# A change to a kernel

A Trainium2 kernel in raw Bass. Each change is traced through the code before it is run; then its result is given, and at the end why.

## The inputs

The reference program's inputs, by name, type and shape:

~~~text
L0_attn_x: float32 [8, 256, 128]
L0_attn_norm_w: float32 [128]
L0_attn_Wq: float32 [128, 128]
L0_attn_bq: float32 [128]
L0_attn_Wk: float32 [128, 128]
L0_attn_bk: float32 [128]
L0_attn_Wv: float32 [128, 128]
L0_attn_bv: float32 [128]
L0_attn_Wo: float32 [128, 128]
L0_attn_bo: float32 [128]
L0_ffn_w_gate: float32 [128, 8]
L0_ffn_b_gate: float32 [8]
L0_ffn_W1: float32 [8, 128, 512]
L0_ffn_b1: float32 [8, 512]
L0_ffn_W2: float32 [8, 512, 128]
L0_ffn_b2: float32 [8, 128]
~~~

## The kernel

This version passes the check below. Parts that the changes do not touch are left out, as marked.

~~~python
from contextlib import ExitStack
import numpy as np
import concourse.bass as bass
from concourse import mybir
F32 = mybir.dt.float32
BF16 = mybir.dt.bfloat16
I32 = mybir.dt.int32
U32 = mybir.dt.uint32
ALU = mybir.AluOpType
ACT = mybir.ActivationFunctionType
AX = mybir.AxisListType
P = 128
D = 128
B, T = 8, 256
NT = B * T // P
NQ = NT // 4
NE, HID = 8, 512
HC = HID // P
NS = NT + NE - 1
WCOLS = HID + HC + D
ECOLS = WCOLS + HC * D
SPL = 3
RING = 12
OUT = 6
WRING = 3
NTOK = NT * P
CAP = NTOK + P
RW = 2 * D + 2
ID, PR = 2 * D, 2 * D + 1
REGIONS = NE * CAP
GATE = ([(0, 4, 0, 2, 0), (4, 8, 1, 3, 0), (8, 12, 0, 4, 0), (12, 16, 1, 4, 4 * NE)],
        [(0, 4, 0, 0, 0), (4, 8, 1, 0, 4 * NE), (8, 12, 0, 0, 0), (12, 14, 2, 4, 0), (14, 16, 3, 2, 0)])
CHUNK = ([(0, 4, 1, 2, 6), (4, 8, 2, 3, 7), (8, 16, 4, 4, 6)],
         [(0, 8, 2, 0, 1), (8, 12, 3, 0, 1), (12, 14, 4, 4, 5), (14, 16, 5, 2, 4)])
CNT_BANK = (2, 3)
MID_UNITS = [(0, 2), (2, 4), (4, 8), (8, 12), (12, 16)]
NU = len(MID_UNITS)
V_BANK = (6, 7, 6, 7, 7)
QK_BANK = (2, 4, 2, 4, 2)
MID_DVE = (1, 1, 4, 2, 2)
RES_AT = [(0, 1), (0, 3), (1, 1)]
LATE_UNITS = [(0, 4), (4, 8), (8, 12), (12, 14), (14, 16)]
NH, HD = 16, 8
NPAIR = NH // 2
BLK = 6
JROWS = BLK * HD
SROWS = 2 * JROWS
MROW = SROWS
KROWS = MROW + 3
NEG1_PAIR = -1082081408
LN_EPS, RMS_EPS = 1e-5, 1e-6
NEG = -1e30
SCALE = 1.0 / float(np.sqrt(np.float32(HD)))
C_ID, C_UP, C_MS, C_ONE, C_J, C_REV, C_BASE, C_PADR = 0, 128, 256, 384, 512, 528, 536, 544
C_T = C_PADR + NE
C_ROW = C_T + NS
C_IDS = C_ROW + NS
C_PAD = C_IDS + NT
C_END = C_PAD + 1
# ... lines 60 to 75 left out
def build(nc, x_in, wqkvo, cols_in, rows_in, w_gate, experts_in, const_in, out):
    ctx = ExitStack()
    with ctx:
        def sb(name, shape, dt=F32):
            return ctx.enter_context(nc.sbuf_tensor(name, shape, dt))
        def sem(name):
            return ctx.enter_context(nc.semaphore(name))
        def sems(name, n):
            return [sem(f"{name}{i}") for i in range(n)]
        bank = [ctx.enter_context(nc.psum_tensor(f"bank{i}", [P, 512], F32)) for i in range(8)]
# ... lines 86 to 136 left out
        padi = sb("padi", [P, NE], I32)
        zero = sb("zero", [P, D])
        low = sb("low", [P, P])
        xs_sb = sb("xs_sb", [P, RING, RW])
# ... lines 141 to 143 left out
        yb = sb("yb", [P, 2, D])
        ys_sb = sb("ys_sb", [P, OUT, D])
        res = sb("res", [P, 2, D])
        xnT = sb("xnT", [P, 2, 4 * P])
# ... lines 148 to 163 left out
        disp_d = [nc.dram_tensor(f"disp_d{f}", [REGIONS + 1, RW], F32, kind="Internal").ap() for f in range(2)]
        x_d = nc.dram_tensor("x_d", [NTOK, D], F32, kind="Internal").ap()
        sp_d = nc.dram_tensor("sp_d", [B * 2 * BLK * P, T], BF16, kind="Internal").ap()
# ... lines 167 to 170 left out
        zero_s = sem("zero_set")
# ... lines 172 to 211 left out
        e_yc = sems("out_scaled", 2)
        e_st = sems("out_scattered", OUT)
        x_ld = sems("x_reloaded", NQ)
        w_nw = sem("weights_scaled")
# ... lines 216 to 249 left out
        def need(eng, s, n):
            if not isinstance(n, int) or n > 0:
                eng.wait_ge(s, n)
        def loaded(engine, ap, top):
            _, values = nc.values_load_multi_w_load_instructions(
                ap, engines=[engine], min_val=0, max_val=top,
                skip_runtime_bounds_check_because="the table's arithmetic keeps it in range")
            return values
        def scattered(f, k, n):
            return 16 * (f * len(range(k, NS, OUT)) + n)
        def units(n):
            return ([(4 * q, 4 * q + 4) for q in range(NQ)], MID_UNITS, LATE_UNITS)[n]
        def width(q):
            return (MID_UNITS[q][1] - MID_UNITS[q][0]) * P
        def unit_of(b):
            n = next(n for n, (t0, t1) in enumerate(MID_UNITS) if t0 <= 2 * b < t1)
            return n, slice((2 * b - MID_UNITS[n][0]) * P, (2 * b + 2 - MID_UNITS[n][0]) * P)
        MM_BANK = dict(skip_group_check=True)
# ... lines 268 to 270 left out
        def _(sp):
# ... lines 272 to 279 left out
            def tok_view(dram, q):
                return dram[4 * q * P:4 * (q + 1) * P, :].rearrange("(t p) d -> p t d", p=P)
            def pad_rows(f, experts_):
                sp.wait_ge(pad_s, 2)
                sp.wait_ge(r_pad, f + 1)
                for e, r in zip(experts_, loaded(mybir.EngineType.SP, padi[0:1, experts_.start:experts_.stop],
                                                 REGIONS + 1 - P)):
                    sp.dma_start(disp_d[f][bass.ds(r, P), :], pad[:, :]).then_inc(d_pad[f], 16)
            def tile_loads(f):
                sp.wait_ge(r_row, f + 1)
                rows_ = loaded(mybir.EngineType.SP, rowi[0:1, 0:4], REGIONS + 1 - P)
                sp.wait_ge(d_tok[f], 16 * NT)
                sp.wait_ge(d_pad[f], 16 * NE)
                for t in range(NS):
                    if t >= RING:
                        sp.wait_ge(e_st[(t - RING) % OUT], scattered(f, (t - RING) % OUT, (t - RING) // OUT + 1))
                    sp.dma_start(xs_sb[:, t % RING, :], disp_d[f][bass.ds(rows_[t % 4], P), :]
                                 ).then_inc(e_xs[t % RING], 16)
                    if t % 4 == 3:
                        rows_ = loaded(mybir.EngineType.SP, rowi[0:1, t + 1:min(t + 5, NS)], REGIONS + 1 - P)
            def all_scattered(f):
                for k in range(OUT):
                    sp.wait_ge(e_st[k], scattered(f, k, len(range(k, NS, OUT))))
            def split_stores(*seqs):
                for b in seqs:
                    q, toks = unit_of(b)
                    sp.wait_ge(q_cp, q + 1)
                    sp.wait_ge(q_spl, q + 1)
                    for t, first, last in ((0, spl[:, q % SPL, 0:1, 0, toks].broadcast_to((P, 3, T)),
                                            spl[:, q % SPL, 1:4, 0, toks]),
                                           (1, spl[:, q % SPL, 1:4, 1, toks], spl[:, q % SPL, 0:3, 1, toks])):
                        dst = sp_d[(2 * b + t) * t_rows:(2 * b + t + 1) * t_rows, :].rearrange(
                            "(c r) n -> r c n", c=BLK)
                        sp.dma_start(dst[:, 0:3, :], first).then_inc(q_std[b], 16)
                        sp.dma_start(dst[:, 3:6, :], last).then_inc(q_std[b], 16)
            def stack_load(b, k, half):
                r0 = b * (2 * t_rows)
                if half == 0:
                    sp.wait_ge(q_std[b], 64)
                need(sp, a_st, 12 * (b - 2) + 6 * half + 6)
                for j in range(2):
                    rows_j = slice(JROWS * j, JROWS * (j + 1))
                    for t, buf in ((0, qz[k][rows_j, half, j, :, :]),
                                   (1, ks[k][rows_j, 4 * half:4 * half + 4, :])):
                        src = sp_d[bass.ds(r0 + t * t_rows, t_rows), :].rearrange("(c g r) n -> c g (r n)", c=BLK, g=4)
                        sp.dma_start(buf, src[:, 2 * half + j, :]).then_inc(a_stk[k][half], 16)
            def max_rows(b, k, half):
                sp.wait_ge(a_mtc, 2 * b + half + 1)
                sp.dma_start(qz[k][MROW:MROW + 3, half, :, :, :].rearrange("s j i n -> s (j i n)"), mT[:, half, :]
                             ).then_inc(a_m[half], 16)
            tile_loads(0)
            all_scattered(0)
            for q in range(NQ):
                sp.dma_start(x[:, 4 * q:4 * q + 4, :], tok_view(x_d, q)).then_inc(x_ld[q], 16)
            sp.wait_ge(static_s, 6)
            split_stores(0, 1)
            stack_load(0, 0, 0)
            stack_load(0, 0, 1)
            stack_load(1, 1, 0)
            max_rows(0, 0, 0)
            stack_load(1, 1, 1)
            split_stores(2)
            stores = {(0, 0): (3,), (0, 1): (4,), (1, 1): (5,), (2, 1): (6,), (3, 1): (7,)}
            for b in range(B):
                for half in range(2):
                    if half == 0:
                        max_rows(b, b % 2, 1)
                    elif b + 1 < B:
                        max_rows(b + 1, (b + 1) % 2, 0)
                    split_stores(*stores.get((b, half), ()))
                    if b + 2 < B:
                        stack_load(b + 2, b % 2, half)
            pad_rows(1, range(0, NE // 2))
            tile_loads(1)
            all_scattered(1)
        @block.gpsimd
        def _(pool):
            pool.memset(mhalf[:, :], -0.5).then_inc(zero_s, 1)
            pool.memset(zero[:, :], 0.0).then_inc(zero_s, 1)
            pool.memset(pad[:, :], 0.0).then_inc(pad_s, 1)
            def stack_fill(k):
                pool.memset(qz[k][:, :, :, :, :].rearrange("p h j i n -> p (h j i n)").bitcast(F32), 0.0
                            ).then_inc(static_s, 1)
                pool.memset(ks[k][:, :, :].rearrange("p g n -> p (g n)").bitcast(I32), NEG1_PAIR
                            ).then_inc(static_s, 1)
            def ln_scale(n, q):
                t0, t1 = units(n)[q]
                ts = slice(t0, t1)
                mul, add = (1.0 + RMS_EPS, RMS_EPS * LN_EPS) if n == 1 else (1.0, LN_EPS)
                pool.wait_ge(ln_mv[n], q + 1)
                pool.tensor_scalar(vs[:, ts], mv[:, ts, 1], mul, add, ALU.mult, ALU.add).then_inc(ln_vs[n], 1)
                pool.wait_ge(ln_vs[n], q + 1)
                pool.tensor_tensor(rs[:, ts], vs[:, ts], mhalf[:, 0:t1 - t0], ALU.pow
                                   ).then_inc(ln_rs[n], 1)
            def dispatch(f, c, tiles):
                pool.wait_ge(r_pr[f], c + 1)
                pool.wait_ge(r_slot[f], c + 1)
                for t in tiles:
                    pool.indirect_dma_start(disp_d[f][:, :], bass.IndirectOffsetOnAxis(ap=slot[:, t:t + 1], axis=0),
                                            row[:, t, :], None).then_inc(d_tok[f], 16)
            def expert_tiles(f):
                target = out if f else x_d
                for t in range(NS):
                    pool.wait_ge(e_yc[f], t + 1)
                    pool.indirect_dma_start(
                        target[:, :],
                        bass.IndirectOffsetOnAxis(ap=xs_sb[:, t % RING, ID:ID + 1].bitcast(U32), axis=0),
                        ys_sb[:, t % OUT, :], None, bounds_check=NTOK - 1, oob_is_err=False
                        ).then_inc(e_st[t % OUT], 16)
            stack_fill(0)
            pool.wait_ge(zero_s, 2)
            for q in range(NQ):
                ln_scale(0, q)
            pool.memset(low[:, :], 3e38).then_inc(low_s, 1)
            pool.wait_ge(low_s, 1)
            pool.affine_select(out=low[:, :], in_=low[:, :], pattern=[[1, P]], compare_op=ALU.is_ge, fill=0.0,
                               base=0, channel_multiplier=-1).then_inc(low_s, 1)
            pool.wait_ge(ids_s, 1)
            for c, (t0, t1, _, _, _) in enumerate(CHUNK[0]):
                dispatch(0, c, range(t0, t1))
            stack_fill(1)
            pool.memset(va[:, :, :, :, :], 0.0).then_inc(static_s, 1)
            pool.wait_ge(static_s, 5)
            pool.memset(va[:, :, :, :, HD:HD + 1], 1.0).then_inc(static_s, 1)
            expert_tiles(0)
            def residual(b, op):
                tiles = bass.ds(2 * b, 2)
                bc = lambda row: row.unsqueeze(1).broadcast_to((P, 2, D))
                if op or not isinstance(b, int) or b > 0:
                    pool.wait_ge(q_res, 3 * b + op)
                if op == 0:
                    i1 = pool.tensor_tensor(res[:, :, :], xn[:, tiles, :], bc(norm_w), ALU.mult)
                elif op == 1:
                    i1 = pool.tensor_tensor(res[:, :, :], res[:, :, :], bc(bo), ALU.add)
                else:
                    i1 = pool.tensor_tensor(x[:, tiles, :], x[:, tiles, :], res[:, :, :], ALU.add)
                i1.then_inc(q_res, 1)
            for q in range(NU):
                ln_scale(1, q)
            pool.wait_ge(ln_xn[1], NU)
            pool.wait_ge(ln_xa[1], NU - 1)
            def max_split(b, half):
                n = 2 * b + half
                pool.wait_ge(a_mx, 6 * n + 6)
                need(pool, a_mt, n - 1)
                z_ = zero[:, 0:16].rearrange("p (q h) -> p q h", q=2)
                m_ = mh[:, half, :, :, :].rearrange("p q j h -> p q (j h)")
                r_, s_ = mr[:, half, :, :], mb[:, half, :, :, :]
                pool.tensor_tensor(s_[:, :, 0, :], m_, z_, ALU.add).then_inc(a_mch, 1)
                pool.wait_ge(a_mch, 4 * n + 1)
                pool.tensor_tensor(r_, m_, s_[:, :, 0, :], ALU.subtract).then_inc(a_mch, 1)
                pool.wait_ge(a_mch, 4 * n + 2)
                pool.tensor_tensor(s_[:, :, 1, :], r_, z_, ALU.add).then_inc(a_mch, 1)
                pool.wait_ge(a_mch, 4 * n + 3)
                pool.tensor_tensor(r_, r_, s_[:, :, 1, :], ALU.subtract).then_inc(a_mch, 1)
                pool.wait_ge(a_mch, 4 * n + 4)
                pool.tensor_tensor(s_[:, :, 2, :], r_, z_, ALU.add).then_inc(a_mb, 1)
            def mask(b, half, pp, late):
                pool.wait_ge(a_e, 12 * b + 6 * half + 3 * pp + 2 + late)
                n = 2 * pp + late
                need(pool, a_pm, 8 * b + 4 * half + n - 3)
                if not isinstance(b, int):
                    pool.tensor_tensor(turn[:, n:n + 1], zero[:, 0:1], zero[:, 0:1], ALU.add)
                if late:
                    p_ = pT[:, 3 * pp + 2, :].rearrange("p (h n) -> p h n", h=4)
                else:
                    p_ = pT[:, 3 * pp:3 * pp + 2, :].rearrange("p u (j n) -> p (u j) n", j=2)[:, :, 0:P]
                pool.affine_select(out=p_, in_=p_, pattern=[[0, 4], [1, P]], compare_op=ALU.is_ge, fill=0.0,
                                   base=0, channel_multiplier=-1).then_inc(a_pm, 1)
            def step(b, half, more=True):
                if half == 0:
                    max_split(b, 1)
                elif more:
                    max_split(b + 1, 0)
                for n in range(4 if more or half == 0 else 2):
                    mask(b, half, n // 2, n % 2)
                    if isinstance(b, int) and b >= 6:
                        if b == 6 and n > 0:
                            residual(6 + half, n - 1)
                    elif (half, n) in RES_AT:
                        residual(b, RES_AT.index((half, n)))
                    if isinstance(b, int) and b >= 5 and (half, n) == (0, 1):
                        ln_scale(2, b - 5)
            max_split(0, 0)
            for half in range(2):
                step(0, half)
            with pool.Fori(0, 2) as i:
                for k in range(2):
                    for half in range(2):
                        step(2 * i + 1 + k, half)
            for b in (5, 6, 7):
                for half in range(2):
                    step(b, half, more=b < 7)
            dispatch(1, 0, range(0, 3))
            ln_scale(2, 3)
            dispatch(1, 0, range(3, 8))
            dispatch(1, 1, range(8, 9))
            ln_scale(2, 4)
            dispatch(1, 1, range(9, 12))
            dispatch(1, 2, range(12, 14))
            dispatch(1, 3, range(14, 16))
            expert_tiles(1)
        @block.scalar
        def _(act):
            def ln_apply(n, q, tiles=None):
                act.wait_ge(ln_nb[n], q + 1)
                t0, t1 = units(n)[q]
                for t in tiles or range(t0 + (2, MID_DVE[q], q == 4)[n], t1):
                    i1 = act.activation(xn[:, t, :], x[:, t, :], ACT.Identity, bias=nb[:, t:t + 1],
                                        scale=rs[:, t:t + 1])
                if not tiles or t == t1 - 1:
                    i1.then_inc(ln_xa[n], 1)
            def gate_copy(f, g):
                t0, t1, tb, _, _ = GATE[f][g]
                act.wait_ge(g_T[f], g + 1)
                if g >= 2:
                    act.wait_ge(g_lg[f], g - 1)
                act.copy(gT[:, g % 2, 0:(t1 - t0) * P], bank[tb][:, 0:(t1 - t0) * P]).then_inc(g_Tc[f], 1)
            def route_exp(f, c):
                t0, t1 = CHUNK[f][c][0:2]
                act.wait_ge(r_sh[f], c + 1)
                act.activation(ex[:, t0:t1, :], sh[:, t0:t1, :], ACT.Exp).then_inc(r_ex[f], 1)
            def pad_rows(f, experts_):
                act.wait_ge(pad_s, 2)
                act.wait_ge(r_pad, f + 1)
                for e0 in range(experts_.start, experts_.stop, 4):
                    for r in loaded(mybir.EngineType.Activation, padi[0:1, e0:e0 + 4], REGIONS + 1 - P):
                        act.dma_start(disp_d[f][bass.ds(r, P), :], pad[:, :]).then_inc(d_pad[f], 16)
            def expert_tiles(f):
                def copy_T(t, par):
                    act.wait_ge(e_T[f], t + 1)
                    need(act, e_h[f], t - 1)
                    act.copy(xsT[:, par, :], bank[par][:, 0:P]).then_inc(e_Tc[f], 1)
                def relu(t, par, k):
                    act.wait_ge(e_h[f], t + 1)
                    need(act, e_y[f], t - 1)
                    for c in range(2):
                        mm = act.activation(hT[:, par, c, :], bank[2 + 2 * par][:, c * P:(c + 1) * P], ACT.Relu,
                                            bias=ew[:, k, HID + c:HID + c + 1])
                    mm.then_inc(e_ha[f], 1)
                def step(t, k, do_T=True, do_h=True):
                    if do_T:
                        copy_T(t + 2, k % 2)
                    if do_h:
                        relu(t + 1, (k + 1) % 2, (k + 1) % WRING)
                copy_T(0, 0)
                copy_T(1, 1)
                relu(0, 0, 0)
                for t in range(NS):
                    step(t, t, do_T=t + 2 < NS, do_h=t + 1 < NS)
            act.dma_start(wg[:, :], w_gate).then_inc(gate_s, 16)
            act.dma_start(b_gate[:, :], rows_in[3 * D:3 * D + NE].partition_broadcast(P)).then_inc(gate_s, 16)
            act.dma_start(cst[:, :], const_in).then_inc(cst_s, 16)
            ln_apply(0, 0)
            gate_copy(0, 0)
            act.wait_ge(cst_s, 16)
            act.copy(cb[:, :], cst[:, 0:C_J]).then_inc(cb_s, 1)
            ln_apply(0, 1)
            gate_copy(0, 1)
            route_exp(0, 0)
            ln_apply(0, 2)
            ln_apply(0, 3)
            gate_copy(0, 2)
            gate_copy(0, 3)
            route_exp(0, 1)
            route_exp(0, 2)
            pad_rows(0, range(NE))
            expert_tiles(0)
            act.wait_ge(attw_s, 48)
            def quad_copy(q):
                act.wait_ge(q_T, q + 1)
                need(act, q_v, q - 1)
                act.copy(xnT[:, q % 2, 0:width(q)], bank[q % 2][:, 0:width(q)]).then_inc(q_Tc, 1)
            def quad_split1(q):
                act.wait_ge(q_qk, q + 1)
                if q >= SPL:
                    t0, t1 = MID_UNITS[q - SPL]
                    for b in range(t0 // 2, t1 // 2):
                        act.wait_ge(q_std[b], 64)
                for t in range(2):
                    mm = act.activation(spl[:, q % SPL, 0, t, 0:width(q)],
                                        bank[QK_BANK[q] + t][:, 0:width(q)], ACT.Identity,
                                        bias=cols[:, t:t + 1])
                mm.then_inc(q_s1, 1)
            def quad_split2(q):
                act.wait_ge(q_r, q + 1)
                act.copy(spl[:, q % SPL, 1, :, 0:width(q)], qkr[:, q % 2, :, 0:width(q)]).then_inc(q_s2, 1)
            def quad_repeat(q):
                w = width(q)
                act.wait_ge(q_s1, q + 1)
                act.copy(spl[:, q % SPL, 2, 1, 0:w], spl[:, q % SPL, 0, 1, 0:w])
                act.wait_ge(q_s2, q + 1)
                act.copy(spl[:, q % SPL, 2, 0, 0:w], spl[:, q % SPL, 1, 0, 0:w]).then_inc(q_cp, 1)
            ln_apply(1, 0)
            quad_copy(0)
            ln_apply(1, 1)
            quad_copy(1)
            quad_split1(0)
            quad_split1(1)
            quad_split2(0)
            quad_repeat(0)
            quad_copy(2)
            quad_split2(1)
            quad_repeat(1)
            ln_apply(1, 3)
            quad_copy(3)
            quad_split1(2)
            ln_apply(1, 4)
            quad_split2(2)
            quad_repeat(2)
            quad_copy(4)
            quad_split1(3)
            quad_split1(4)
            def exp_unit(b, half, u):
                n = 12 * b + 6 * half + u
                act.wait_ge(a_st, n + 1)
                need(act, a_pv, 2 * (2 * b + half - 1) + 1 + u // 3
                     if not isinstance(b, int) or 2 * b + half > 0 else 0)
                act.activation(pT[:, u, :], bank[2 + u % 2][:, :], ACT.Exp, scale=SCALE
                               ).then_inc(a_e, 1)
            def max_copy(b, half):
                act.wait_ge(a_mt, 2 * b + half + 1)
                need(act, a_m[half], 16 * b)
                act.copy(mT[:, half, :], bank[6][0:24, 0:P].bitcast(BF16)).then_inc(a_mtc, 1)
            def out_copy(b, half):
                act.wait_ge(a_pv, 2 * (2 * b + half) + 2)
                need(act, a_oT, 2 * b)
                act.copy(oT[half][:, :, :], bank[4 + half][:, :].rearrange("p (g n) -> p g n", g=2)
                         ).then_inc(a_ot, 1)
            def step(b, half, more, first=False):
                for u in range(6):
                    exp_unit(b, half, u)
                    if u == 2:
                        if half == 0:
                            max_copy(b, 1)
                        elif more:
                            max_copy(b + 1, 0)
                    if u == 3 and not (first and half == 0):
                        out_copy(b if half else b - 1, 1 - half)
                    if u == 3 and half == 1 and not first:
                        act.wait_ge(a_aT, b)
                        act.copy(anT[:, :], bank[7][:, 0:T]).then_inc(a_aTc, 1)
                    if isinstance(b, int) and b in (5, 6) and (half, u) in LATE_APPLY:
                        t = LATE_APPLY.index((half, u)) + 4 * (b - 5)
                        ln_apply(2, b - 5, tiles=[t])
                    if not more:
                        if (half, u) == (1, 0):
                            route_exp(1, 0)
                        if (half, u) == (1, 2):
                            gate_copy(1, 2)
                        if (half, u) == (1, 5):
                            route_exp(1, 1)
            LATE_APPLY = [(1, 0), (1, 1), (1, 4), (1, 5)]
            max_copy(0, 0)
            quad_split2(3)
            quad_repeat(3)
            step(0, 0, True, first=True)
            quad_split2(4)
            quad_repeat(4)
            step(0, 1, True, first=True)
            with act.Fori(0, 2) as i:
                for k in range(2):
                    for half in range(2):
                        step(2 * i + 1 + k, half, True)
            for b in (5, 6, 7):
                for half in range(2):
                    step(b, half, b < 7)
            out_copy(7, 1)
            gate_copy(1, 3)
            act.wait_ge(a_aT, B)
            act.copy(anT[:, :], bank[7][:, 0:T]).then_inc(a_aTc, 1)
            route_exp(1, 2)
            ln_apply(2, 4)
            gate_copy(1, 4)
            route_exp(1, 3)
            pad_rows(1, range(NE // 2, NE))
            expert_tiles(1)
        @block.vector
        def _(dve):
            def ln_stats(n, q):
                t0, t1 = units(n)[q]
                if n == 0:
                    dve.wait_ge(x_in_s[q], 16)
                elif n == 1:
                    dve.wait_ge(x_ld[t0 // 4], 16)
                else:
                    dve.wait_ge(a_x, t1 // 2)
                for t in range(t0, t1):
                    i1 = dve.bn_stats(st6[:, t, :], x[:, t, :])
                i1.then_inc(ln_st[n], 1)
                dve.wait_ge(ln_st[n], q + 1)
                for t in range(t0, t1):
                    i1 = dve.bn_aggr(mv[:, t, :], st6[:, t, :])
                i1.then_inc(ln_mv[n], 1)
            def ln_bias(n, q):
                t0, t1 = units(n)[q]
                ts = slice(t0, t1)
                dve.wait_ge(ln_rs[n], q + 1)
                dve.scalar_tensor_tensor(nb[:, ts], mv[:, ts, 0], -1.0, rs[:, ts], ALU.mult, ALU.mult
                                         ).then_inc(ln_nb[n], 1)
            def ln_apply(n, q):
                t0, t1 = units(n)[q]
                dve.wait_ge(ln_rs[n], q + 1)
                mine = (2, MID_DVE[q % NU], (0, 0, 4, 2, 1)[q % NU])[n]
                for t in range(t0, t0 + mine):
                    i1 = dve.tensor_scalar(xn[:, t, :], x[:, t, :], mv[:, t, 0:1], rs[:, t:t + 1],
                                           ALU.subtract, ALU.mult)
                i1.then_inc(ln_xn[n], 1)
            def gate_copy(f, g):
                t0, t1, tb, _, _ = GATE[f][g]
                dve.wait_ge(g_T[f], g + 1)
                if g >= 2:
                    dve.wait_ge(g_lg[f], g - 1)
                dve.tensor_copy(gT[:, g % 2, 0:(t1 - t0) * P], bank[tb][:, 0:(t1 - t0) * P]).then_inc(g_Tc[f], 1)
            chained = [0, 0]
            def chain(f, ins):
                chained[f] += 1
                ins.then_inc(r_ch[f], 1)
                dve.wait_ge(r_ch[f], chained[f])
# ... lines 699 to 725 left out
            def route_prob(f, c):
                ts = slice(*CHUNK[f][c][0:2])
                dve.wait_ge(r_ex[f], c + 1)
                chain(f, dve.tensor_reduce(den[:, ts], ex[:, ts, :], AX.X, ALU.add))
                chain(f, dve.reciprocal(mx[:, ts], den[:, ts]))
                dve.tensor_scalar(row[:, ts, PR], mx[:, ts], 0.5, None, ALU.mult).then_inc(r_pr[f], 1)
            def route_slot(f, c):
                t0, t1, _, _, rb = CHUNK[f][c]
                n, ts = t1 - t0, slice(t0, t1)
                dve.wait_ge(r_rk[f], c + 1)
                by_tile = [v_[:, NE * t0:NE * t1].rearrange("p (e t) -> p t e", e=NE) for v_ in (incl, onehot)]
                dve.tensor_tensor(slotm[:, ts, :], bank[rb][:, 0:NE].unsqueeze(1).broadcast_to((P, n, NE)),
                                  by_tile[0], ALU.add).then_inc(r_sm[f], 1)
                dve.wait_ge(r_sm[f], c + 1)
                chain(f, dve.tensor_tensor(slotm[:, ts, :], slotm[:, ts, :], by_tile[1], ALU.mult))
                chain(f, dve.tensor_reduce(slotf[:, ts], slotm[:, ts, :], AX.X, ALU.add))
                dve.scalar_tensor_tensor(slot[:, ts], best[:, ts], -float(CAP), slotf[:, ts], ALU.mult, ALU.add
                                         ).then_inc(r_slot[f], 1)
            def pad_table(f):
                dve.wait_ge(r_cnt, f + 1)
                dve.tensor_tensor(padi[:, :], bank[CNT_BANK[f]][:, 0:NE], cst[:, C_PADR:C_PADR + NE], ALU.add
                                  ).then_inc(r_pad, 1)
# ... lines 748 to 767 left out
            def expert_tiles(f):
                def relu(t, par, k):
                    dve.wait_ge(e_h[f], t + 1)
                    need(dve, e_y[f], t - 1)
                    for c in range(2, HC):
                        i1 = dve.tensor_scalar(hT[:, par, c, :], bank[3 + 2 * par][:, (c - 2) * P:(c - 1) * P],
                                               ew[:, k, HID + c:HID + c + 1], 0.0,
                                               ALU.add, ALU.max)
                    i1.then_inc(e_hd[f], 1)
                def weights(t, k):
                    need(dve, e_yb[f], t - WRING + 1)
                    dve.tensor_scalar(ew[:, k, :],
                                      experts[:, bass.ds(te_[t % 4], 1), 0:WCOLS].rearrange("p a c -> p (a c)"),
                                      1.0, None, ALU.mult).then_inc(e_w[f], 1)
                def bias(t):
                    dve.wait_ge(e_y[f], t + 1)
                    need(dve, e_yc[f], t - 1)
                    dve.tensor_tensor(yb[:, t % 2, :], bank[6 + t % 2][:, 0:D],
                                      ew[:, t % WRING, HID + HC:WCOLS], ALU.add).then_inc(e_yb[f], 1)
                def scale(t):
                    dve.wait_ge(e_yb[f], t + 1)
                    need(dve, e_st[t % OUT], scattered(f, t % OUT, t // OUT))
                    k = t % RING
                    dve.scalar_tensor_tensor(ys_sb[:, t % OUT, :], yb[:, t % 2, :], xs_sb[:, k, PR:PR + 1],
                                             xs_sb[:, k, D:2 * D], ALU.mult, ALU.add).then_inc(e_yc[f], 1)
                dve.wait_ge(r_te, f + 1)
                te_ = list(loaded(mybir.EngineType.DVE, te[0:1, 0:4], NE - 1))
                dve.wait_ge(e_all, 16 * NE)
                for t in range(WRING):
                    weights(t, t)
                relu(0, 0, 0)
                for t in range(NS):
                    if t + 1 < NS:
                        relu(t + 1, (t + 1) % 2, (t + 1) % WRING)
                    bias(t)
                    if 0 < t < NS - 1:
                        scale(t - 1)
                    if t + WRING < NS:
                        if (t + WRING) % 4 == 0:
                            te_ = loaded(mybir.EngineType.DVE, te[0:1, t + WRING:min(t + WRING + 4, NS)], NE - 1)
                        weights(t + WRING, t % WRING)
                    if t >= NS - 2:
                        scale(t)
# ... lines 811 to 848 left out
            def quad_rest(q):
                par, w = q % 2, width(q)
                dve.wait_ge(q_s1, q + 1)
                need(dve, q_spl, q - 1)
                for t in range(2):
                    i1 = dve.scalar_tensor_tensor(qkr[:, par, t, 0:w], bank[QK_BANK[q] + t][:, 0:w],
                                                  cols[:, t:t + 1], spl[:, q % SPL, 0, t, 0:w],
                                                  ALU.add, ALU.subtract)
                i1.then_inc(q_r, 1)
            def quad_vbias(q):
                t0, t1 = MID_UNITS[q]
                dve.wait_ge(q_v, q + 1)
                dve.tensor_tensor(v[:, t0:t1, :], bank[V_BANK[q]][:, 0:width(q)].rearrange("p (t d) -> p t d", d=D),
                                  bv.unsqueeze(1).broadcast_to((P, t1 - t0, D)), ALU.add).then_inc(q_vc, 1)
            def quad_split3(q):
                w = width(q)
                dve.wait_ge(q_s2, q + 1)
                dve.tensor_tensor(spl[:, q % SPL, 3, :, 0:w], qkr[:, q % 2, :, 0:w], spl[:, q % SPL, 1, :, 0:w],
                                  ALU.subtract).then_inc(q_spl, 1)
# ... lines 868 to 880 left out
            def ln_out(q):
                ln_bias(1, q)
                ln_apply(1, q)
# ... lines 884 to 902 left out
            def v_spread(b, k):
                need(dve, a_pv, 4 * (b - 1))
                dve.tensor_scalar(va[:, k, :, :, 0:HD], v[:, bass.ds(2 * b, 2), :].rearrange(
                    "p t (h d) -> p t h d", h=NH), 1.0, None, ALU.mult).then_inc(a_va, 1)
            def normalise(b, qt):
                dve.wait_ge(a_oT, 2 * b + qt + 1)
                o = bank[7 - qt][:, :].rearrange("p (g j c) -> p g j c", g=NPAIR, j=2)
                dve.reciprocal(rl[:, qt, :, :], o[:, :, :, HD]).then_inc(a_rl, 1)
                dve.wait_ge(a_rl, 2 * b + qt + 1)
                dve.tensor_tensor(an[:, qt, :].rearrange("p (j g d) -> p g j d", j=2, g=NPAIR), o[:, :, :, 0:HD],
                                  rl[:, qt, :, :].unsqueeze(3).broadcast_to((P, NPAIR, 2, HD)), ALU.mult
                                  ).then_inc(a_an, 1)
            def add_out(b):
                dve.wait_ge(a_wo, b + 1)
                dve.wait_ge(q_res, 3 * b + 3)
                dve.tensor_tensor(x[:, bass.ds(2 * b, 2), :],
                                  bank[7][:, 0:2 * D].rearrange("p (t d) -> p t d", t=2),
                                  x[:, bass.ds(2 * b, 2), :], ALU.add).then_inc(a_x, 1)
# ... lines 921 to 969 left out
            def late_stats(q):
                t0, t1 = units(2)[q]
                dve.wait_ge(a_x, t1 // 2)
                for t in range(t0, t1):
                    i1 = dve.bn_stats(st6[:, t, :], x[:, t, :])
                i1.then_inc(ln_st[2], 2)
                dve.wait_ge(ln_st[2], 2 * q + 2)
                for t in range(t0, t1):
                    i1 = dve.bn_aggr(mv[:, t, :], st6[:, t, :])
                i1.then_inc(ln_mv[2], 1)
            def last_mask(n):
                u0 = 3 if n == 2 else 5
                dve.wait_ge(low_s, 2)
                dve.wait_ge(a_e, 12 * (B - 1) + 6 + n + 3)
                dve.wait_ge(a_pm, 8 * (B - 1) + 4 + n)
                if n == 3:
                    p_ = pT[:, u0, :].rearrange("p (h n) -> p h n", h=4)
                else:
                    p_ = pT[:, u0:u0 + 2, :].rearrange("p u (j n) -> p (u j) n", j=2)[:, :, 0:P]
                dve.tensor_tensor(p_, p_, low[:, :].unsqueeze(1).broadcast_to((P, 4, P)), ALU.min
                                  ).then_inc(a_pm, 1)
# ... lines 991 to 1025 left out
        def _(pe):
            def idle_work(b, n):
                for _ in range(n):
                    pe.matmul(bank[b][:, 0:P], zero[:, :], zero[:, :], start=True, stop=True)
            def all_dispatched(f):
                pe.wait_ge(d_tok[f], 16 * NT)
                pe.wait_ge(d_pad[f], 16 * NE)
# ... lines 1033 to 1053 left out
            def logits(f, g):
                t0, t1, _, lb, col = GATE[f][g]
                pe.wait_ge(g_Tc[f], g + 1)
                for t in range(t0, t1):
                    c0 = col + (t - t0) * NE
                    mm = pe.matmul(bank[lb][:, c0:c0 + NE], gT[:, g % 2, (t - t0) * P:(t - t0 + 1) * P], wg[:, :],
                                   start=True, stop=True)
                mm.then_inc(g_lg[f], 1)
            def ranks(f, c):
                rb = CHUNK[f][c][4]
                if c == 0:
                    pe.wait_ge(mask_s, 2)
                need(pe, r_cum[f], c)
                if c == 1 and f == 1:
                    pe.wait_ge(r_sm[1], 1)
                if c == 2 and f == 0:
                    pe.wait_ge(r_sm[0], 1)
                pe.matmul(bank[rb][:, 0:NE], cb[:, C_ONE:C_ONE + P], cum[:, c, :], start=True, stop=False)
                pe.wait_ge(r_oh[f], c + 1)
                pe.matmul(bank[rb][:, 0:NE], cb[:, C_UP:C_UP + P], sum_e[:, c, :], start=False, stop=True
                          ).then_inc(r_rk[f], 1)
            def counts(f):
                n = len(CHUNK[f])
                pe.wait_ge(r_cum[f], n)
                pe.matmul(bank[CNT_BANK[f]][:, 0:NE], cb[:, C_ONE:C_ONE + P], cum[:, n, :], start=True, stop=True
                          ).then_inc(r_cnt, 1)
            def expert_tiles(f):
                def turn(t):
                    k = t % RING
                    pe.wait_ge(e_xs[k], 16 * (f * len(range(k, NS, RING)) + t // RING + 1))
                    need(pe, e_Tc[f], t - 1)
                    pe.transpose(bank[k % 2][:, 0:P], xs_sb[:, k, 0:D], ident).then_inc(e_T[f], 1)
                def hidden(t, i, k):
                    pe.wait_ge(e_Tc[f], t + 1)
                    pe.wait_ge(e_w[f], t + 1)
                    need(pe, e_ha[f], t - 1)
                    need(pe, e_hd[f], t - 1)
                    for c in range(HC):
                        mm = pe.matmul(bank[2 + 2 * (k % 2) + c // 2][:, (c % 2) * P:(c % 2 + 1) * P],
                                       ew[:, k % WRING, c * P:(c + 1) * P], xsT[:, k % 2, :], start=True, stop=True)
                    mm.then_inc(e_h[f], 1)
                def output(t, k):
                    e = te_[t % 4]
                    pe.wait_ge(e_ha[f], t + 1)
                    pe.wait_ge(e_hd[f], t + 1)
                    need(pe, e_yb[f], t - 1)
                    for c in range(HC):
                        w2 = experts[:, bass.ds(e, 1), WCOLS + c * D:WCOLS + (c + 1) * D]
                        mm = pe.matmul(bank[6 + k % 2][:, 0:D], hT[:, k % 2, c, :],
                                       w2.rearrange("p a c -> p (a c)"), start=(c == 0), stop=(c == HC - 1))
                    mm.then_inc(e_y[f], 1)
                turn(0)
                turn(1)
                hidden(0, 0, 0)
                te_ = loaded(mybir.EngineType.PE, te[0:1, 0:4], NE - 1)
                for t in range(NS):
                    if t + 2 < NS:
                        turn(t + 2)
                    if t + 1 < NS:
                        hidden(t + 1, 0, t + 1)
                    output(t, t)
                    if t % 4 == 3:
                        te_ = loaded(mybir.EngineType.PE, te[0:1, t + 1:min(t + 5, NS)], NE - 1)
            gate_turn(0, 0)
            pe.wait_ge(gate_s, 32)
            logits(0, 0)
            gate_turn(0, 1)
            pe.wait_ge(cb_s, 1)
            ranks(0, 0)
            logits(0, 1)
            gate_turn(0, 2)
            gate_turn(0, 3)
            logits(0, 2)
            ranks(0, 1)
            logits(0, 3)
            ranks(0, 2)
            counts(0)
            pe.wait_ge(r_row, 1)
            idle_work(5, 35)
            all_dispatched(0)
            idle_work(5, 9)
            expert_tiles(0)
            idle_work(5, 22)
            for k in range(OUT):
                pe.wait_ge(e_st[k], scattered(0, k, len(range(k, NS, OUT))))
            idle_work(5, 22)
            pe.wait_ge(w_nw, 1)
            def quad_turn(q):
                t0, t1 = MID_UNITS[q]
                pe.wait_ge(ln_xn[1], q + 1)
                pe.wait_ge(ln_xa[1], (1, 2, 2, 3, 4)[q])
                need(pe, q_Tc, q - 1)
                for t in range(t0, t1):
                    mm = pe.transpose(bank[q % 2][:, (t - t0) * P:(t - t0 + 1) * P], xn[:, t, :], ident)
                mm.then_inc(q_T, 1)
            def quad_qk(q, parts=(0, 1)):
                pe.wait_ge(q_Tc, q + 1)
                need(pe, q_r, q - 1)
                for t in parts:
                    mm = pe.matmul(bank[QK_BANK[q] + t][:, 0:width(q)], wt[:, t, :], xnT[:, q % 2, 0:width(q)],
                                   start=True, stop=True)
                if parts[-1] == 1:
                    mm.then_inc(q_qk, 1)
            def quad_v(q):
                need(pe, q_vc, q if q == 4 else q - 1)
                for t in range(MID_UNITS[q][1] - MID_UNITS[q][0]):
                    mm = pe.matmul(bank[V_BANK[q]][:, t * D:(t + 1) * D], xnT[:, q % 2, t * P:(t + 1) * P],
                                   wt[:, 2, :], start=True, stop=True)
                mm.then_inc(q_v, 1)
            quad_turn(0)
            quad_turn(1)
            quad_qk(0)
            quad_qk(1)
            quad_v(0)
            quad_turn(2)
            quad_v(1)
            quad_qk(2)
            quad_turn(3)
            quad_v(2)
            quad_qk(3)
            quad_turn(4)
            maskS = cb[:, C_MS:C_MS + P]
            def scores_q(b, bh, k, half, u):
                pp, w = divmod(u, 3)
                if u == 0:
                    pe.wait_ge(a_stk[k][half], 64 * (bh + 1))
                need(pe, a_mx, 12 * b + 6 * half + u - 1)
                o = bank[u % 2]
                if w < 2:
                    pair = 4 * half + 2 * pp + w
                    ov = o[:, :].rearrange("p (j n) -> p j n", j=2)
                    pe.matmul(ov[:, :, P:T], ident_b, maskS.unsqueeze(1).broadcast_to((P, 2, P)),
                              start=True, stop=False, **MM_BANK)
                    for j in range(2):
                        mm = pe.matmul(ov[:, j, :], qz[k][0:SROWS, half, j, pair - 4 * half, P:T],
                                       ks[k][0:SROWS, pair, :],
                                       start=False, stop=True, **MM_BANK)
                else:
                    ov = o[:, :].rearrange("p (h n) -> p h n", h=4)
                    pe.matmul(ov, ident_b, maskS.unsqueeze(1).broadcast_to((P, 4, P)),
                              start=True, stop=False, **MM_BANK)
                    for h in range(4):
                        pair = 4 * half + 2 * pp + h // 2
                        mm = pe.matmul(ov[:, h, :], qz[k][0:SROWS, half, h % 2, pair - 4 * half, 0:P],
                                       ks[k][0:SROWS, pair, 0:P],
                                       start=False, stop=True, **MM_BANK)
                mm.then_inc(a_s, 1)
            def scores_k(b, k, half, u):
                pp, w = divmod(u, 3)
                if u == 0:
                    pe.wait_ge(a_m[half], 16 * (b + 1))
                need(pe, a_e, 12 * b + 6 * half + u - 1)
                o = bank[2 + u % 2]
                if w < 2:
                    pair = 4 * half + 2 * pp + w
                    ov = o[:, :].rearrange("p (j n) -> p j n", j=2)
                    mm = pe.matmul(ov, ks[k][0:KROWS, pair, 0:P], qz[k][0:KROWS, half, :, pair - 4 * half, :],
                                   start=True, stop=True, **MM_BANK)
                else:
                    ov = o[:, :].rearrange("p (i j n) -> p i j n", i=2, j=2)
                    for i in range(2):
                        pair = 4 * half + 2 * pp + i
                        mm = pe.matmul(ov[:, i, :, :], ks[k][0:KROWS, pair, P:T],
                                       qz[k][0:KROWS, half, :, pair - 4 * half, P:T],
                                       start=True, stop=True, **MM_BANK)
                mm.then_inc(a_st, 1)
            def pv(b, k, half, pp):
                pe.wait_ge(a_pm, 8 * b + 4 * half + 2 * pp + 2)
                if pp == 0:
                    need(pe, a_ot, 2 * b + half - 1)
                    if half == 0:
                        pe.wait_ge(a_va, b + 1)
                o = bank[4 + half]
                for late in range(2):
                    for h in range(4):
                        pair, j = 4 * half + 2 * pp + h // 2, h % 2
                        if late:
                            mm = pe.matmul(o[32 * h:32 * h + 32, pp * T + P:(pp + 1) * T],
                                           va[:, k, 1, 8 * j + pair, :], pT[:, 3 * pp + 2, h * P:(h + 1) * P],
                                           start=False, stop=True, **MM_BANK)
                        else:
                            mm = pe.matmul(o[32 * h:32 * h + 32, pp * T:(pp + 1) * T], va[:, k, 0, 8 * j + pair, :],
                                           pT[:, 3 * pp + h // 2, j * T:(j + 1) * T],
                                           start=True, stop=False, **MM_BANK)
                mm.then_inc(a_pv, 1)
            def turn_max(b, half):
                pe.wait_ge(a_mb, 2 * b + half + 1)
                o = bank[6][0:24, 0:P].bitcast(BF16)
                for qt in range(2):
                    mm = pe.transpose(o[:, qt * P:(qt + 1) * P],
                                      mb[:, half, qt, :, :].rearrange("p s h -> p (s h)"), ident_b)
                mm.then_inc(a_mt, 1)
            def turn_out(b, qt):
                pe.wait_ge(a_ot, 2 * b + 2)
                for g in range(4):
                    mm = pe.transpose(bank[7 - qt][:, g * P:(g + 1) * P], oT[g // 2][:, g % 2, qt * P:(qt + 1) * P],
                                      ident)
                mm.then_inc(a_oT, 1)
            def turn_norm(b):
                pe.wait_ge(a_an, 2 * b + 2)
                for qt in range(2):
                    mm = pe.transpose(bank[7][:, qt * P:(qt + 1) * P], an[:, qt, :], ident)
                mm.then_inc(a_aT, 1)
            def project(b):
                pe.wait_ge(a_aTc, b + 1)
                for qt in range(2):
                    mm = pe.matmul(bank[7][:, qt * D:(qt + 1) * D], anT[:, qt * P:(qt + 1) * P], wt[:, 3, :],
                                   start=True, stop=True)
                mm.then_inc(a_wo, 1)
            def step(b, bh, k, half, more, first=False):
                for u in range(6):
                    scores_k(b, k, half, u)
                    if more:
                        scores_q(b + 1, bh, 1 - k, half, u)
                    if u == 1 and half:
                        pv(b, k, 0, 1)
                    elif u == 1 and not first:
                        pv(b - 1, 1 - k, 1, 1)
                    if u == 2:
                        if half == 0:
                            if not first:
                                pe.wait_ge(a_mtc, 2 * b + 1)
                            turn_max(b, 1)
                        elif more:
                            if not first:
                                pe.wait_ge(a_an, 2 * b)
                            pe.wait_ge(a_mtc, 2 * b + 2)
                            turn_max(b + 1, 0)
                    if first and (half, u) == (0, 3):
                        pe.wait_ge(q_r, NU)
                    if first and (half, u) == (0, 5):
                        quad_v(4)
                    if u == 4:
                        pv(b, k, half, 0)
                    if half == 0 and not first:
                        if u == 4:
                            need(pe, a_x, b - 1)
                            turn_out(b - 1, 0)
                        if u == 5:
                            pe.wait_ge(a_mtc, 2 * b + 2)
                            turn_out(b - 1, 1)
                    if half == 1 and not first:
                        if u == 2:
                            turn_norm(b - 1)
                        if u == 4:
                            project(b - 1)
                    if not more:
                        late_routing(half, u)
            def late_routing(half, u):
                if (half, u) == (0, 1):
                    pe.wait_ge(a_mx, 12 * B)
                    gate_turn(1, 0)
                    gate_turn(1, 1)
                if (half, u) == (0, 3):
                    logits(1, 0)
                if (half, u) == (0, 5):
                    logits(1, 1)
                if (half, u) == (1, 1):
                    ranks(1, 0)
                    gate_turn(1, 2)
                if (half, u) == (1, 3):
                    logits(1, 2)
                if (half, u) == (1, 5):
                    ranks(1, 1)
            pe.wait_ge(q_Tc, NU)
            idle_work(0, 10)
            for u in range(6):
                scores_q(0, 0, 0, 0, u)
                if u == 1:
                    quad_v(3)
                if u == 3:
                    quad_qk(4, (0,))
            quad_qk(4, (1,))
            pe.wait_ge(q_vc, 3)
            scores_q(0, 0, 0, 1, 0)
            turn_max(0, 0)
            for u in range(1, 6):
                scores_q(0, 0, 0, 1, u)
            pe.wait_ge(a_mtc, 1)
            pe.wait_ge(q_r, NU)
            for half in range(2):
                step(0, 0, 0, half, True, first=True)
            pe.wait_ge(q_vc, NU)
            with pe.Fori(0, 2) as i:
                for half in range(2):
                    step(2 * i + 1, i + 1, 1, half, True)
                for half in range(2):
                    step(2 * i + 2, i + 1, 0, half, True)
            for half in range(2):
                step(5, 3, 1, half, True)
            for half in range(2):
                step(6, 3, 0, half, True)
            for half in range(2):
                step(7, 3, 1, half, False)
            pv(7, 1, 1, 1)
            pe.wait_ge(a_x, 7)
            turn_out(7, 0)
            pe.wait_ge(a_e, 12 * B)
            gate_turn(1, 3)
            turn_out(7, 1)
            logits(1, 3)
            turn_norm(7)
            project(7)
            ranks(1, 2)
            idle_work(6, 5)
            gate_turn(1, 4)
            logits(1, 4)
            idle_work(6, 2)
            ranks(1, 3)
            counts(1)
            idle_work(6, 30)
            all_dispatched(1)
            idle_work(6, 9)
            expert_tiles(1)
_INS = ["x", "wqkvo", "cols", "rows", "w_gate", "experts", "const"]
def kernel(L0_attn_x, L0_attn_norm_w, L0_attn_Wq, L0_attn_bq, L0_attn_Wk, L0_attn_bk, L0_attn_Wv, L0_attn_bv,
           L0_attn_Wo, L0_attn_bo, L0_ffn_w_gate, L0_ffn_b_gate, L0_ffn_W1, L0_ffn_b1, L0_ffn_W2, L0_ffn_b2):
    import concourse.bacc as bacc
    from concourse.bass_utils import run_bass_kernel_spmd
    f = lambda a: np.asarray(a)
    perm = np.arange(D).reshape(2, 2, NPAIR // 2, HD).transpose(1, 0, 3, 2).reshape(-1)
    wq, wk, wv, wo = (f(w).T for w in (L0_attn_Wq, L0_attn_Wk, L0_attn_Wv, L0_attn_Wo))
    pad = np.zeros(D - NE, f(L0_ffn_b_gate).dtype)
    w2 = f(L0_ffn_W2).reshape(NE, HC, P, D).transpose(0, 2, 1, 3).reshape(NE, P, HC * D)
    b2 = np.broadcast_to(f(L0_ffn_b2)[:, None, :], (NE, P, D))
    b1 = f(L0_ffn_b1).reshape(NE, HC, P).transpose(0, 2, 1)
    arrays = {
        "x": f(L0_attn_x).reshape(B * T, D),
        "wqkvo": np.stack([wq[:, perm], wk[:, perm], wv, wo], axis=1),
        "cols": np.stack([f(L0_attn_bq)[perm], f(L0_attn_bk)[perm], f(L0_attn_norm_w)], axis=1),
        "rows": np.concatenate([f(L0_attn_norm_w), f(L0_attn_bv), f(L0_attn_bo), f(L0_ffn_b_gate), pad]),
        "w_gate": f(L0_ffn_w_gate),
        "experts": np.concatenate([f(L0_ffn_W1), b1, b2, w2], axis=2).reshape(NE * P, ECOLS),
        "const": constants(),
    }
    nc = bacc.Bacc("TRN2", target_bir_lowering=False, num_devices=1)
    arrays = {f"in_{n}": np.ascontiguousarray(arrays[n]) for n in _INS}
    args = [nc.dram_tensor(n, a.shape, mybir.dt.from_np(a.dtype), kind="ExternalInput").ap()
            for n, a in arrays.items()]
    out = nc.dram_tensor("out_0", (B * T, D), F32, kind="ExternalOutput").ap()
    build(nc, *args, out)
    r = run_bass_kernel_spmd(nc, [arrays], core_ids=[0])
    return r.results[0]["out_0"].reshape(B, T, D)
~~~

## The check

Each version is built for the chip and then run in the instruction-level simulator with its race detector on. The run must end, and the outputs must be finite and agree with the reference within bounds. A version can fail by a data race, a semaphore race, a deadlock, NaN or inf, wrong values, a read of memory that it has not written, or a refusal by the build. The simulator fills memory that was never written with NaN and refuses most reads of bytes that still belong to an earlier tile.

## Change 1, to the kernel above

~~~diff
--- before.py
+++ after.py
@@ -1315,6 +1315,9 @@
                     logits(1, 2)
                 if (half, u) == (1, 5):
                     ranks(1, 1)
+                if half == 1 or u == 5:
+                    for _ in range(2):
+                        pe.matmul(bank[1][:, 3 * P:4 * P], zero[:, :], zero[:, :], start=True, stop=True)
             pe.wait_ge(q_Tc, NU)
             idle_work(0, 10)
             for u in range(6):
~~~

### Trace

1. The single hunk adds, at the end of `late_routing(half, u)` on TensorE, two matmuls `bank[1][:, 3 * P:4 * P]` from `zero` × `zero` with `start=True, stop=True`, under `half == 1 or u == 5`. It touches PSUM bank 1, columns 384 to 511 on 128 partitions, and reads `zero`. It adds no wait and no increment.

2. When do they run? `late_routing` is called under `if not more`, so only in `step(7, 3, 1, half, False)`. The points are (0,5) and (1,0) to (1,5): 7 points, 14 matmuls, each pair after that point's routing work.

3. Are the operands legal and written? `zero` is `[P, D]` fp32 in SBUF. The output is 128 fp32 columns, bytes 1536 to 2047 of one bank, the shape `idle_work` uses. `pool.memset(zero...)` is followed by `pool.wait_ge(zero_s, 2)` before `ln_scale(0, q)`, and TensorE has since waited on much that follows from it. The write precedes these reads.

4. Who else uses bank 1 in step 7? `scores_q` writes `bank[u % 2]`, only under `more`. Its last reader is settled by `pe.wait_ge(a_mx, 12 * B)` (96) at (0,1). After that, `GATE[1]` gives transpose banks 0, 1, 0, 2, 3 and logit banks 0, 0, 0, 4, 2. `CHUNK[1]` gives rank banks 1, 1, 5, 4. Bank 1 therefore serves `gate_turn(1, 1)`, `ranks(1, 0)` and `ranks(1, 1)`. The body of `gate_turn` and the VectorE call order are left out.

5. Point (0,5): can the zeros hit gate group 1 before it is copied? `gate_copy` reads `bank[1][:, 0:512]` for tiles 4 to 8, which includes columns 384 to 511. `logits(1, 1)` runs at (0,5) ahead of the new lines and opens with `pe.wait_ge(g_Tc[f], g + 1)`, value 2. Both printed forms of `gate_copy` increment `g_Tc` on the copy instruction itself, so the copy is complete. That wait covers (0,5) and also (1,0), where no routing work is issued.

6. Is the accumulation in `ranks` disturbed? The Trainium skill, "PSUM — Partial Sum Buffer", states that a `first_mm` matmul clears written-bits over the whole bank but leaves data alone, and that matmuls complete in program order. The `start=True` and `start=False` pair of `ranks` is issued whole before the new matmuls. The rank values in columns 0 to 7 keep their data, and the next `ranks` opens with `start=True` again. Values are unaffected by the bits.

7. Point (1,1): `ranks(1, 0)` writes `bank[1][:, 0:8]` and increments `r_rk[1]` to 1. `route_slot(1, 0)` on VectorE does `dve.wait_ge(r_rk[f], c + 1)`, then reads `bank[rb][:, 0:NE]` with rb = 1 and increments `r_sm[1]` to 1. After `ranks(1, 0)`, TensorE issues `gate_turn(1, 2)` into bank 0 and then the two new writes into bank 1. Does anything order those writes against that read?

8. The printed waits on TensorE from (1,1) onward include the following, and `scores_k` repeats its `a_e` wait at each later point. (1,2): `need(pe, a_e, ...)` and `a_an` ≥ 14 in `turn_norm(6)`. (1,3): `g_Tc[1]` ≥ 3. (1,4): `a_pm` and `a_ot` in `pv`, then `a_aTc` ≥ 7. The first wait on `r_sm[1]` is `pe.wait_ge(r_sm[1], 1)` inside `ranks(1, 1)` at (1,5). That line exists to keep TensorE out of bank 1 until the read ends. The writes at (1,1) to (1,4) all come before it. In the other direction the new matmuls increment nothing. The read is released by `r_rk[1]` = 1, which fires before the (1,1) pair. No printed line orders the two.

9. Do disjoint columns save it? The read covers bytes 0 to 31 and the writes cover bytes 1536 to 2047, both on all four quadrants. The same skill page states that a TensorE write and a VectorE read on one bank × quadrant collide even at disjoint columns, and that PSUM must be guarded by bank. This is raw Bass, so only the written waits apply. The pair is an unordered bank conflict.

10. Point (1,5) repeats the pattern. `ranks(1, 1)` raises `r_rk[1]` to 2, which releases the read in `route_slot(1, 1)`, and the two zero matmuls follow directly in bank 1 with nothing between them. `r_sm[1]` = 2 cannot be awaited there, since the only instruction between is the rank matmul itself.

11. Remaining places. No semaphore count changes, so no wait becomes unsatisfiable or ambiguous. Later bank 1 writes, `turn(1)` in `expert_tiles(1)`, follow on the same engine in order. No space is added.

12. Weighing: the unordered TensorE write against the VectorE read of bank 1 is present on every schedule, first at (1,1) and again at (1,5). No bytes overlap, so wrong values are not expected ahead of it. A pass would need a detector that judges by bytes alone. The forecast is a data race reported as a PSUM bank conflict on bank 1.

Verdict before the run: it fails with a data race (chance of passing: 30 in 100).

### Result

The version failed with a data race.

~~~text
PsumBankConflict: PSUM bank conflict (core 0): DVE READ(bank1) and the earlier PE WRITE(bank1) both use PSUM bank 1, partitions 0-31, and nothing orders them: the earlier instruction is PE instruction #1266 and engine DVE is only synchronized with PE instructions through #1254.
Prior Instruction I-6674 :  PE Matmult out=[dt.float32@bank1_set+384:[[512, 128], [1, 128]]] in=[dt.float32@zero_set:[[128, 128], [1, 128]], dt.float32@zero_set:[[128, 128], [1, 128]]] start_tensor_calc=True stop_tensor_calc=True tile_size=(128, 128) tile_position=(0, 0) 
Current Instruction I-3666 : DVE TensorTensor wait:S[route_ranks1]>=1 out=[dt.float32@slotm_set:[[128, 128], [1, 64]]] in=[dt.float32@bank1_set:[[512, 128], [0, 8], [1, 8]], dt.float32@incl_set:[[128, 128], [1, 8], [8, 8]]] op=AluOpType.add  update:S[route_ranks_read1]++1
~~~

## Trying a fix

Steps 7 to 9 found it: PE instruction #1266, the zero write to `bank1` at column 384, is unordered with the DVE read of `bank1` for `slotm`, released by `route_ranks1` >= 1. Step 10 names its twin at (1,5). A repair needs a bank whose last reader is awaited.

~~~diff
--- before.py
+++ after.py
@@ -1317,6 +1317,8 @@
                     ranks(1, 1)
                 if half == 1 or u == 5:
+                    pe.wait_ge(a_e, 12 * (B - 1) + 6 * half + u)
                     for _ in range(2):
-                        pe.matmul(bank[1][:, 3 * P:4 * P], zero[:, :], zero[:, :], start=True, stop=True)
+                        pe.matmul(bank[2 + (u + 1) % 2][:, 3 * P:4 * P], zero[:, :], zero[:, :],
+                                  start=True, stop=True)
             pe.wait_ge(q_Tc, NU)
             idle_work(0, 10)
~~~

The zeros go to the bank that `scores_k` fills next, once `a_e` shows its last `exp_unit` read done. Up to (1,4), the next `scores_k` waits for the same count and overwrites the bank with `start=True`. At (1,5) the count is 95, and `pv(7, 1, 1, 1)` needs later masks anyway, so no deadlock is expected. Left-out VectorE code using bank 2 or 3 is the remaining risk, and a small one. Chance of passing: 93 in 100.

The patched version passed the check.

The patched version passed, but was not run on a chip. The patch cures the fault: all seven filler pairs stay, moved to bank 2 or 3 behind the last `exp_unit` read, so the place of step 10 is mended too. Given up are bank 1 and filler that runs ahead of that read. Up to (1,4) the wait repeats the next one in `scores_k`; at (1,5) it is new. That no left-out VectorE access conflicts was a guess; the run reported none.

## Why change 1 failed

The deciding rule comes from the Trainium skill, "PSUM — Partial Sum Buffer": two engines must be ordered per bank × quadrant, even on disjoint columns. Before the change, `pe.wait_ge(r_sm[1], 1)` in `ranks(1, 1)` protected the read in `route_slot(1, 0)`: TensorE did not write bank 1 between that read's release and this wait.

A chip is exposed too: by that page, an overlap in time raises `PSUM_COLLISION` and can give the read wrong data. Whether these two accesses overlap on a chip is not run.

The trace in hindsight. The forecast was right. Steps 7 to 9 decided it and hold. The last sentence of step 10 does not follow: a wait for `r_sm[1]` ≥ 2 can be written between `ranks(1, 1)` and the filler, since `route_slot(1, 1)` is released by the rank matmul. Whether VectorE would always reach it rests on the left-out call order. The fault of step 10 does not depend on this.

The result settles the doubt of step 12: the detector judges two engines' accesses in PSUM by bank and partitions, not by bytes. The second fault of step 10, against `route_slot(1, 1)` at (1,5), was not reported. The patched version lacks it because its filler no longer writes bank 1.

Steps 4, 5, 7 and 8 rested partly on the left-out `gate_turn` and the left-out VectorE call order. The message shows that nothing there ordered the reported pair.

To carry over. When filler matmuls are added in raw Bass, list every VectorE or ScalarE access to the bank × quadrants that the filler writes, and find the wait that orders the filler before or after each one. Unused columns of the same bank × quadrant give no protection.
